# A change to a kernel

A Trainium2 kernel in raw Bass. Each change is traced through the code before it is run; then its result is given, and at the end why.

## The inputs

From the reference program:

~~~python
kernel_name = 'mk_decoder_postln_d1_seqx_r4_cb35d7'
~~~

The reference program's inputs, by name, type and shape:

~~~text
x: float32 [4, 1024, 256]
ctx_1024: float32 [4, 64, 256]
L0_attn_W_in: float32 [512, 256]
L0_attn_conv_w: float32 [256, 1, 5]
L0_attn_conv_b: float32 [256]
L0_attn_a_param: float32 [256]
L0_attn_W_out: float32 [256, 256]
L0_attn_ln_w: float32 [256]
L0_attn_ln_b: float32 [256]
L0_xattn_Wq: float32 [256, 256]
L0_xattn_Wk: float32 [256, 256]
L0_xattn_Wv: float32 [256, 256]
L0_xattn_gru_wih: float32 [768, 256]
L0_xattn_gru_whh: float32 [768, 256]
L0_xattn_gru_bih: float32 [768]
L0_xattn_gru_bhh: float32 [768]
L0_xattn_slot_norm_w: float32 [256]
L0_xattn_input_norm_w: float32 [256]
L0_ffn_gate_w: float32 [8, 256]
L0_ffn_expert_w: float32 [8, 256, 256]
~~~

## The kernel

This version passes the check below. Parts that the changes do not touch are left out, as marked.

~~~python
from contextlib import ExitStack
import concourse.bass as bass
from concourse import mybir
ALU = mybir.AluOpType
ACT = mybir.ActivationFunctionType
F32 = mybir.dt.float32
F32R = mybir.dt.float32r
I32 = mybir.dt.int32
AX_X = mybir.AxisListType.X
P = 128
BANK = 512
EPS_LN = 1e-5
EPS_RMS = 1e-6
EPS_ATTN = 1e-6
B = 4
ITERS = 3
RSQRT_SEED = 0x5F3759DF
PASSES = ((0, 0), (1, 0), (0, 1))
def decoder_layer(nc, x, xT, ctxT, vecs, w_inT, w_outT, wq, wkT, wvT, wihT, whhT, gateT, expertT,
                  lnw, lnb, ident_in, order_in, out, x1_dram):
    TOK, D = x.shape
    M = ctxT.shape[1] // B
    T = TOK // B
    C = D // P
    J = T // BANK
    TJ = BANK // P
    NT = T // P
    G3 = wihT.shape[1]
    E = gateT.shape[1]
# ... lines 30 to 34 left out
    U = J * C
    SCALE = float(D) ** -0.5
    ROW = D + 2
    REGION = P + TOK
# ... lines 39 to 41 left out
    TG = 3
# ... lines 43 to 45 left out
    assert C == 2 and J == 2 and TJ == 4 and 2 * M == P and vecs.shape[2] == NV
# ... lines 47 to 50 left out
    rows = nc.dram_tensor("sorted_rows", (E * REGION + P, ROW), F32, kind="Internal").ap()
    ew_dram = nc.dram_tensor("expert_plus", (D, E * D), F32, kind="Internal").ap()
    pads = rows[0:E * REGION].rearrange("(e r) d -> r e d", e=E)[0:P]
# ... lines 54 to 58 left out
    with root:
        def space(stack, side=None):
            def sb(name, shape, dt=F32):
                return stack.enter_context(nc.sbuf_tensor(name, shape, dt, side=side))
            return sb
        def sem(name):
            return root.enter_context(nc.semaphore(name))
        sb = space(root)
        psum = root.enter_context(nc.psum_tensor("psum", [P, 8, BANK], F32))
        alias = ExitStack()
        sba = space(alias)
        early_hi = sba("early_hi", [P, C * B * T])
        early_lo = sba("early_lo", [P, C * B * T + 2 * C * HALO])
        alias.close()
        slots = [sb("slots_hi", [P, C, B, T], F32R), sb("slots_lo", [P, C, B, T], F32R)]
        sb("slots_end", [P, 2 * C * HALO])
        full = sb("slots_full", [P, C, B, T])
# ... lines 76 to 85 left out
        s_hi, s_lo, sq_done, ssum_done = sem("s_hi"), sem("s_lo"), sem("sq_done"), sem("ssum_done")
# ... lines 87 to 117 left out
        x1_T, x1_ev, x1_hi, x1_lo = sem("x1_T"), sem("x1_ev"), sem("x1_hi"), sem("x1_lo")
# ... lines 119 to 121 left out
        ctx_sq, ctx_ms, ctx_act, ctx_n = sem("ctx_sq"), sem("ctx_ms"), sem("ctx_act"), sem("ctx_n")
        kv_scaled, neg_set = sem("kv_scaled"), sem("neg_set")
        k_mm, k_ev, v_mm, v_ev = sem("k_mm"), sem("k_ev"), sem("v_mm"), sem("v_ev")
        fold_mm, fold_ev = sem("fold_mm"), sem("fold_ev")
        vp_mm, vp_hi, vp_sub, vp_lo = sem("vp_mm"), sem("vp_hi"), sem("vp_sub"), sem("vp_lo")
        wh_hi, wh_lo = sem("wh_hi"), sem("wh_lo")
        bias_set = sem("bias_set")
        score_mm, topped, exped, inverted = sem("score_mm"), sem("topped"), sem("exped"), sem("inverted")
        stack_hi, stack_lo, d_mm, d_ln, d_rd = sem("stack_hi"), sem("stack_lo"), sem("d_mm"), sem("d_ln"), sem("d_rd")
        attn_done, at_hi, at_lo = sem("attn_done"), sem("at_hi"), sem("at_lo")
# ... lines 132 to 137 stand in the diff
        x1_in3 = [sem(f"x1_in3_{r}") for r in range(2)]
        e_half, s_half = sem("e_half"), sem("s_half")
        w_add, w_mid, d_dve, ew_in = sem("w_add"), sem("w_mid"), sem("d_dve"), sem("ew_in")
        corner_set, plus_out = sem("corner_set"), sem("plus_out")
        tile_mm, score_ev, row_ev, sq_ev = sem("tile_mm"), sem("score_ev"), sem("row_ev"), sem("sq_ev")
        route, rank_mm, dest_step, send_set = (
            sem("route"), sem("rank_mm"), sem("dest_step"), sem("send_set"))
        row_out = [sem(f"row_out_{g}") for g in range(5)]
        tab, base_set, more_set = sem("tab"), sem("base_set"), sem("more_set")
        gat_in = [sem(f"gat_in_{r}") for r in range(4)]
# ... lines 148 to 165 left out
        sbo("before_sums", [P, 2, T])
        stack_f = sbo("stack_f", [P, T])
# ... lines 168 to 170 left out
        inv = sb4("inv", [P, T])
        sc = sb4("sc", [P, T])
        stack = [sb4(f"stack{i}", [P, T], F32R) for i in range(2)]
# ... lines 174 to 177 left out
        at = [sb4(f"at{i}", [P, T], F32R) for i in range(3)]
# ... lines 179 to 192 left out
        Z_B, XN_B, S_B = 2, 5, 6
        TURNS = (0, 4, 1)
        PAIRS = ITERS * 2
        QU = 2 * U
        NB = 2 * J
        LAST = PAIRS - 1
        UL = QU * LAST
# ... lines 200 to 209 left out
        NSOON = 5 * TG
        NE = NSOON // TG
        NLAST = NTL - NSOON
# ... lines 213 to 234 left out
        def part(p):
            if p < NG - 1:
                return p % 2, slice(0, TG)
            return (NG - 1) % 2, slice(0, TG - 1) if p == NG - 1 else slice(TG - 1, TG)
# ... lines 239 to 242 left out
        def r_bank(u):
            return TURNS[2 * u % 3]
        def hn_bank(u):
            return TURNS[(2 * u + 1) % 3]
# ... lines 247 to 252 left out
        def blk(j):
            return slice(j * BANK, (j + 1) * BANK)
        def seq(k, h):
            return 2 * (k % 2) + h
        def place(q):
            return q // U, (q // C) % J, q % C
        def block_of(i):
            return i // J, blk(i % J)
# ... lines 261 to 272 left out
        gates = sb1("gates", [P, 2, C, T])
# ... lines 274 to 288 left out
        oidx = sbg("out_index", [P, 4, TG], I32)
        a_cnt, a_full, a_ends, a_first, a_from, a_rise = (
            sbg(f"soon_{name}", [P, E]) for name in ("cnt", "full", "ends", "first", "from", "rise"))
        a_passed = sbg("soon_passed", [P, NSOON, E])
        a_exp, a_row = sbg("soon_exp", [P, NSOON]), sbg("soon_row", [P, NSOON])
        a_base, a_off = sbg("soon_base", [P, NSOON], I32), sbg("soon_off", [P, NSOON], I32)
        ring.close()
        p2 = ExitStack()
        sb2 = space(p2, "right")
# ... lines 298 to 304 stand in the diff
            return v_ih[b // 2][:, b % 2, w, :]
        HG = G3 // 2
        BM = B * M
        CT = C * T
        H_AT, L_AT = 2 * CT, 2 * CT
        def matrix(flat, at_col, n):
            return flat[:, at_col:at_col + C * n].rearrange("p (c n) -> p c n", c=C)
        def by_tokens(v):
            return v.rearrange("p j (t d) -> p j t d", d=D)
        xF = [matrix(early_hi, CT, T), matrix(early_hi, H_AT + CT, T)]
        cvs = [matrix(early_lo, CT, T), full[:, :, B - 1, :]]
        val = matrix(early_lo, L_AT + CT, T + 2 * HALO)
# ... lines 317 to 326 left out
        GB, VB, OB = 0, 2, 4
        TBS = (6, 7, 0, 1)
        TAPS = K - 1
        H2 = NT // 2
        WINDOWS = ((0, 1, 1, 0), (0, 2, 2, 1), (1, 2, 0, 2), (0, 1, 3, 0), (1, 2, 0, 3), (0, 1, 4, 0), (1, 2, 0, 4))
        FIRST = (0, 1, 3, 5)
        SECOND = (1, 2, 4, 6)
        def turn_bank(i):
            return TBS[i % 4] if i < 2 * H2 else TBS[i % 2]
        def value_bank(i):
            return TBS[i % 2] if i < B else VB + i % 2
        def half(h):
            return slice(h * M, (h + 1) * M)
        def cols_of(j):
            return slice(j * BANK, (j + 1) * BANK)
        def tiles(j):
            return slice(j * TJ, (j + 1) * TJ)
        with nc.Block(no_gpsimd_drain=True) as block:
            @block.sync
            def _(sp):
# ... lines 347 to 359 left out
                def save(b):
                    for j in range(J):
                        sp.wait_ge(x1_ev, H2 * b + H2 // J * (j + 1))
# ... lines 363 to 386 left out
                sp.dma_start(rows[E * REGION:E * REGION + P], pad).then_inc(pad_saved, 16)
# ... lines 388 to 391 left out
                    save(b)
                def load_x1(i):
                    b, cols = block_of(i)
                    if 2 <= i < 6:
                        sp.wait_ge(w_add, i - 1)
                    if i >= 6:
                        sp.wait_ge(w_mid, i - 5)
                    sp.dma_start(x1b[:, i % 2], x1_f[:, :, b, cols]).then_inc(x1_in3[i % 2], 16)
                sp.wait_ge(rc_set, 8)
# ... lines 401 to 411 stand in the diff
                    sp.wait_ge(x1_saved[i], 16 * NB)
                for i in range(NB + 2):
                    load_x1(i)
                sp.wait_ge(tile_mm, 2 * NT)
                sp.wait_ge(plus_out, 16 * (C + 1))
                sp.dma_start(ew, chunks(ew_dram)).then_inc(ew_in, 16)
                for i in range(NB + 2, 2 * NB):
                    load_x1(i)
                def row_of(i):
                    at = a_base[0:1, i:i + 1] if i < NSOON else t_base[0:1, i - NSOON:i - NSOON + 1]
                    return sp.value_load(at)
                def gather(i, at_row, signal):
                    sp.dma_start(gat[:, i % (4 * TG), :], rows[bass.ds(at_row, P), :]).then_inc(signal, 16)
# ... lines 425 to 446 left out
            def _(act):
                def values(b, c):
# ... lines 449 to 458 left out
                    act.activation(cvs[b % 2][:, c, :], val[:, c, 0:T], ACT.Identity, bias=col(c, V_CB),
# ... lines 460 to 466 left out
                def window(w):
                    lo, hi, n1, n2 = WINDOWS[w]
# ... lines 469 to 474 left out
                    act.activation(rss[:, lo:hi], mvs[:, lo:hi, :, 1], ACT.Ln, bias=epsc[:, 2:3]).then_inc(ln_act, 1)
                    act.wait_ge(ln_act, 2 * w + 1)
                    act.activation(rss[:, lo:hi], rss[:, lo:hi], ACT.Exp, scale=-0.5).then_inc(ln_act, 1)
                def first_rows(b, lo=0, hi=NT):
                    act.wait_ge(off1, b + 1)
                    for t in range(lo, hi):
                        act.activation(res[:, b % 2, t, :], res[:, b % 2, t, :], ACT.Identity,
                                       bias=nms[:, 0, t:t + 1], scale=rss[:, 0, t:t + 1]).then_inc(n1_done, 1)
                def second_rows(b, lo=0, hi=NT):
                    act.wait_ge(off2, b + 1)
                    for t in range(lo, hi):
# ... lines 486 to 507 left out
                def keys_values():
# ... lines 509 to 511 left out
                    for c in range(C):
                        act.wait_ge(v_mm, c + 1)
                        twice = psum[:, OB + c, 0:BM].rearrange("p (b h m) -> p b h m", b=B, h=1).broadcast_to(
                            [P, B, 2, M])
# ... lines 516 to 521 left out
                def value_high(i):
                    b, h = i // 2, i % 2
                    act.wait_ge(vp_mm, i + 1)
                    act.activation(vp(0, b)[:, h * HG:(h + 1) * HG], psum[:, value_bank(i), 0:HG],
                                   ACT.Copy).then_inc(vp_hi, 1)
                def value_low(i):
                    b, h = i // 2, i % 2
                    act.wait_ge(vp_sub, i + 1)
                    act.activation(vp(1, b)[:, h * HG:(h + 1) * HG], psum[:, value_bank(i), 0:HG],
                                   ACT.Copy).then_inc(vp_lo, 1)
                def new_slots(b, lo=0, hi=H2):
                    if b == B - 1:
                        act.wait_ge(add_done, NT * B)
                    for q in range(lo, hi):
# ... lines 536 to 540 left out
                        act.activation(slots[0][:, :, b, tok_cols], turned, ACT.Copy).then_inc(x1_hi, 1)
# ... lines 542 to 549 left out
                def spread_roots(f, bank):
# ... lines 551 to 553 left out
                    act.activation(pair_banks(inv), psum[:, bank:bank + J, :], ACT.Copy).then_inc(rstd_done, 1)
# ... lines 555 to 618 left out
                def rms(f):
                    act.wait_ge(ss_mm, NB * (f - 1))
# ... lines 621 to 639 left out
                def r_gate(k, q):
                    c, u = q % C, QU * k + q
                    act.wait_ge(r_mm, u + 1)
                    if u > 2:
                        act.wait_ge(s_dve, u - 2)
                    act.activation(X(u), psum[:, r_bank(u), :], ACT.Sigmoid,
                                   bias=brz[:, c, 0:1]).then_inc(r_act, 1)
                def n_gate(k, q):
                    c, u = q % C, QU * k + q
                    act.wait_ge(t2_dve, u + 1)
                    act.activation(X(u), X(u), ACT.Tanh, bias=col(c, V_BIH + 2)).then_inc(n_act, 1)
                def z_gate(k, q):
                    c, u = q % C, QU * k + q
                    act.wait_ge(z_mm, u + 1)
                    if u > 2:
                        act.wait_ge(s_dve, u - 2)
                    act.activation(Z(u), psum[:, Z_B + u % 2, :], ACT.Sigmoid,
                                   bias=brz[:, c, 1:2]).then_inc(z_act, 1)
                def squares(k, m):
                    h, j = m // J, m % J
                    act.wait_ge(s_dve, QU * k + C * (m + 1))
                    act.wait_ge(ssum_done, NB * k + m)
                    act.activation(sqb[:], full[:, :, seq(k, h), blk(j)], ACT.Square).then_inc(sq_done, 1)
# ... lines 663 to 740 left out
                for k in range(1, LAST):
# ... lines 742 to 775 left out
                    if not later:
                        act.wait_ge(d_mm, PAIRS)
                        act.wait_ge(at_lo, 2 * PAIRS)
# ... lines 779 to 834 left out
            def _(pool):
                def add_bias(b):
                    for q in range(H2):
                        j, a = 2 * q // TJ, 2 * q % TJ
                        part = xts[b][:, j, a:a + 2, :]
                        pool.wait_ge(res_done, H2 * b + q + 1)
# ... lines 841 to 854 left out
                pool.memset(val[:, :, HALO + T:], 0.0).then_inc(consts_set, 1)
# ... lines 856 to 871 left out
                def difference(k, q):
# ... lines 873 to 879 left out
                    pool.tensor_tensor(DF(u), full[:, c, seq(k, h), blk(j)], X(u), ALU.subtract).then_inc(d_pool, 1)
                def add_squares(k, m):
                    n = NB * k + m
                    if m == 2:
                        pool.wait_ge(at_lo, 2 * k + 3)
                    pool.wait_ge(sq_done, n + 1)
                    if k > 0:
                        pool.wait_ge(ss_mm, NB * k)
                    pool.tensor_tensor(ssb[:, m, :], sqb[:, 0, :], sqb[:, 1, :], ALU.add).then_inc(ssum_done, 1)
                def low(k, m, c):
                    h, j = m // J, m % J
                    b = seq(k, h)
                    pool.wait_ge(s_hi, NB * k + m + 1)
                    last = pool.tensor_tensor(slots[1][:, c, b, blk(j)], full[:, c, b, blk(j)],
                                              slots[0][:, c, b, blk(j)].bitcast(F32), ALU.subtract)
                    if c == C - 1:
                        last.then_inc(s_lo, 1)
                def add_x1(i):
                    b, cols = block_of(i)
                    pool.wait_ge(x1_in3[i % 2], 16 * (i // 2 + 1))
                    pool.wait_ge(s_dve, UL - QU + C * (i + 1))
# ... lines 901 to 987 left out
            def _(pe):
                def project(b, lo=0, hi=C):
                    pe.wait_ge(x_in[b % 2], 16 * (b // 2 + 1))
                    for c in range(lo, hi):
                        n = C * b + c
                        for bank, done, free, at_col in ((VB, val_mm, val_ev, D + c * P), (GB, gate_mm, gate_ev, c * P)):
                            if n == 0 and bank == GB:
                                pe.wait_ge(g1_in, 16)
                            for j in range(J):
# ... lines 997 to 1000 left out
                                for k in range(C):
                                    last = pe.matmul(psum[:, bank + j, :], wi[:, k, at_col:at_col + P],
                                                     xF[b % 2][:, k, cols_of(j)], start=k == 0, stop=k == C - 1)
                                last.then_inc(done, 1)
                def output(b, lo=0, hi=NT):
# ... lines 1006 to 1008 left out
                    for t in range(lo, hi):
                        q = t // 2
                        if t % 2 == 0 and H2 * b + q > 1:
                            pe.wait_ge(res_done, H2 * b + q - 1)
                        if b == 1 and t == 0:
                            pe.wait_ge(v_ev, C)
                        for k in range(C):
                            last = pe.matmul(psum[:, OB + q % 2, (t % 2) * D:(t % 2 + 1) * D],
                                             gates[:, b % 2, k, t * P:(t + 1) * P], wo[:, k, :],
                                             start=k == 0, stop=k == C - 1)
                        last.then_inc(out_mm, 1)
                def transposes(b, lo=0, hi=NT):
# ... lines 1021 to 1024 left out
                    for t in range(lo, hi):
# ... lines 1026 to 1033 left out
                        for c in range(C):
                            at_col = c * D + (t % 2) * P
                            last = pe.matmul(psum[:, turn_bank(i), at_col:at_col + P],
                                             res[:, b % 2, t, c * P:(c + 1) * P], ident[:], is_transpose=True,
                                             start=t % 2 == 0 and c == 0, stop=b > 1, skip_group_check=True)
                        last.then_inc(x1_T, 1)
                def low_parts(b):
                    for q in range(H2):
                        i = H2 * b + q
                        pe.wait_ge(x1_hi, i + 1)
                        pe.matmul(psum[:, turn_bank(i), :].rearrange("p (c n) -> p c n", c=C), neg[:],
                                  slots[0][:, :, b, 2 * q * P:2 * (q + 1) * P], start=False, stop=True,
                                  skip_group_check=True).then_inc(x1_rest, 1)
                def context_square():
                    pe.wait_ge(ctx_sq, 1)
                    for c in range(C):
                        last = pe.matmul(psum[:, TBS[1], 0:BM], mean_f[:], kT[:, c, :], start=c == 0, stop=c == C - 1)
                    last.then_inc(ctx_ms, 1)
                def keys_and_values():
                    pe.wait_ge(ctx_n, C)
                    pe.wait_ge(kv_scaled, 2 * C)
                    pe.wait_ge(res_done, H2)
                    for banks, w, done in ((TBS, wk_r, k_mm), ((OB, OB + 1), wv_r, v_mm)):
                        for c in range(C):
                            for k in range(C):
                                last = pe.matmul(psum[:, banks[c], 0:BM], w[:, k, c * P:(c + 1) * P], cx[:, k, :],
                                                 start=k == 0, stop=k == C - 1)
                            last.then_inc(done, 1)
                def folded():
                    pe.wait_ge(k_ev, C)
                    pe.wait_ge(wq_in, 16)
                    for c in range(C):
                        for k in range(C):
                            last = pe.matmul(psum[:, TBS[c], 0:BM], wq_r[:, k, c * P:(c + 1) * P], kT[:, k, :],
                                             start=k == 0, stop=k == C - 1)
                        last.then_inc(fold_mm, 1)
                def value_input(i):
# ... lines 1071 to 1080 left out
                    for k in range(C):
                        last = pe.matmul(psum[:, value_bank(i), 0:HG], v_sb[:, k, b].rearrange("p h m -> p (h m)"),
                                         wih_r[:, k, h * HG:(h + 1) * HG], start=k == 0, stop=k == C - 1)
                    last.then_inc(vp_mm, 1)
                def value_rest(i):
                    b, h = i // 2, i % 2
                    pe.wait_ge(vp_hi, i + 1)
                    pe.matmul(psum[:, value_bank(i), 0:HG], neg[:], vp(0, b)[:, h * HG:(h + 1) * HG],
                              start=False, stop=True, skip_group_check=True).then_inc(vp_sub, 1)
                def spread(f, bank):
                    pe.wait_ge(rr_act, 4 * f + 4)
                    if f == 0:
                        pe.wait_ge(res_done, H2 * (B - 1))
                    else:
                        pe.wait_ge(x1_hi, H2 * B)
                    for t in range(NT):
                        for h in range(2):
                            root = rrs[:, 2 * f + h, t:t + 1].broadcast_to([P, M])
                            last = pe.matmul(psum[half(h), bank + t // TJ, t % TJ * P:(t % TJ + 1) * P], root, ident[:],
                                             start=True, stop=True)
                    last.then_inc(rr_mm, 1)
                def half_scores(f, bank):
                    for j in range(J):
                        for c in range(C):
                            for h in range(2):
                                b = seq(f, h)
                                last = pe.matmul(psum[half(h), bank + j, :], fold[:, c, b, :],
                                                 full[:, c, b, cols_of(j)], start=c == 0, stop=c == C - 1)
                        last.then_inc(score_mm, 1)
                def first_scores(f, bank):
                    pe.wait_ge(fold_ev, C)
                    pe.wait_ge(x1_ev, 2 * H2 * (f + 1))
                    pe.wait_ge(rstd_done, f + 1)
                    if f == 0:
                        pe.wait_ge(x1_low, H2 + 2)
                    half_scores(f, bank)
                def first_sums():
                    pe.wait_ge(stack_lo, 1)
                    for j in range(J):
                        for h in range(2):
                            mine = half(h)
                            last = pe.matmul(psum[mine, S_B + j, :], ones_h[mine, mine].bitcast(F32),
                                             stack_f[mine, cols_of(j)], start=True, stop=True)
                    last.then_inc(d_mm, 1)
                def first_hidden(q, gate, bank):
                    if gate == 0:
                        pe.wait_ge(x1_low, 2 * H2 - 1 + q)
# ... lines 1128 to 1131 left out
                    pairs = [(wh[w][:, i, gate * D + c * P:gate * D + (c + 1) * P], slots[d][:, i, seq(0, h), blk(j)])
# ... lines 1133 to 1179 left out
                def mean_squares(f):
                    pe.wait_ge(ssum_done, NB * (f - 1))
                    pe.wait_ge(d_ln, f)
                    for j in range(J):
                        for h in range(2):
                            pe.matmul(psum[half(h), S_B + j, :], mean_f[:, 0:M], ssb[:, J * h + j, :],
                                      start=True, stop=True).then_inc(ss_mm, 1)
                def scores(f):
                    pe.wait_ge(s_dve, QU * (f - 1))
                    pe.wait_ge(ss_ln, f - 1)
                    half_scores(f, S_B)
                def sums(f):
                    pe.wait_ge(stack_lo, f + 1)
                    for j in range(J):
                        for d in range(2):
                            last = pe.matmul(psum[:, S_B + j, :], ones_h[:], stack[d][:, blk(j)],
                                             start=d == 0, stop=d == 1)
                    last.then_inc(d_mm, 1)
                def gate_mean():
                    pe.wait_ge(gw_in, 16 * (C + 1))
                    pe.wait_ge(d_ln, PAIRS)
                    for c in range(C):
                        last = pe.matmul(psum[:, S_B, 0:E], mean_f[:], eyeg[:, c, P:P + E], start=c == 0, stop=c == C - 1)
                    last.then_inc(g_mean, 1)
                def token_bank(n):
# ... lines 1205 to 1211 left out
                    if n == 30:
                        pe.wait_ge(r_act, UL + QU)
                    if n == 31:
                        pe.wait_ge(t2_dve, UL + QU)
                def token_part(n, c):
                    return psum[:, BANK_OF[n], c * CW:(c + 1) * CW]
                def token_cols(n, w):
                    return slice((n % w) * P, (n % w + 1) * P)
                def token_tile(n):
# ... lines 1221 to 1229 left out
                    for c in range(C):
                        last = pe.matmul(token_part(n, c), full[:, c, b, token_cols(n, NT)], eyeg[:, c, :],
                                         start=True, stop=True)
                    last.then_inc(tile_mm, 1)
                def late_input(n):
# ... lines 1235 to 1237 left out
                    for c in range(C):
                        pe.matmul(token_part(n, c), x1b[:, i % 2, c, token_cols(n, TJ)], eyeg[:, c, :],
                                  start=c == 0, stop=False, skip_group_check=True)
                def late_slots(n):
                    b, i = n // NT, n // TJ
                    for c in range(C):
                        if c == 0:
                            pe.wait_ge(s_dve, UL + QU - 1)
                        elif n % TJ < TJ // 2:
                            pe.wait_ge(s_half, 1)
                        else:
                            pe.wait_ge(s_dve, UL + QU)
                        last = pe.matmul(token_part(n, c), full[:, c, b, token_cols(n, NT)], eyeg[:, c, :],
                                         start=False, stop=True, skip_group_check=True)
                    last.then_inc(tile_mm, 1)
                def ranks(g):
                    n = GROUPS[g][1]
                    pe.wait_ge(route, 7 * (g + 1))
                    if RANK_AFTER[g] is None:
                        pe.wait_ge(t_dve, UL + QU - 1)
# ... lines 1258 to 1266 left out
                def unit(k, q, between=None):
                    h, j, c = place(q)
                    b, u = seq(k, h), QU * k + q
                    between = between or {}
                    begun, late = u < 2, u == QU
                    def hidden(gate):
                        return [(wh[w][:, i, gate * D + c * P:gate * D + (c + 1) * P], slots[d][:, i, b, blk(j)])
                                for i in range(C) for w, d in PASSES]
                    def update(gate):
                        return [(vp(w, b)[:, gate * D + c * P:gate * D + (c + 1) * P],
                                 at[(2 * k + h) % 3][:, blk(j)]) for w in range(2)]
                    def run(bank, pairs, start=True, stop=True):
                        for i, (w, d) in enumerate(pairs):
                            last = pe.matmul(psum[:, bank, :], w, d, start=start and i == 0,
                                             stop=stop and i == len(pairs) - 1, skip_group_check=begun or late)
                        return last
                    if u > 1:
                        pe.wait_ge(t_dve, u - 1)
                    if u == QU:
                        pe.wait_ge(x1_lo, H2)
                    if u == QU + U:
                        pe.wait_ge(x1_lo, 2 * H2)
                    if q == 0 and k > 1:
                        pe.wait_ge(s_hi, NB * (k - 1))
                        pe.wait_ge(s_lo, NB * (k - 1))
                    if not begun:
                        run(r_bank(u), hidden(0), stop=False)
                    if late:
                        pe.wait_ge(r_act, u)
                        run(hn_bank(u), hidden(2)).then_inc(hn_mm, 1)
                        pe.wait_ge(z_act, u - 1)
                        run(Z_B + u % 2, hidden(1), stop=False)
                    if q % U == 0:
                        pe.wait_ge(at_lo, 2 * k + h + 1)
                    run(r_bank(u), update(0), start=False).then_inc(r_mm, 1)
                    if "R" in between:
                        between["R"]()
                    if not late:
                        if u > 0:
                            pe.wait_ge(r_act, u)
                        else:
                            pe.wait_ge(res_done, H2 * B)
                        run(hn_bank(u), hidden(2)).then_inc(hn_mm, 1)
                    if "HN" in between:
                        between["HN"]()
                    if u > 0:
                        pe.wait_ge(t2_dve, u)
                    run(XN_B, update(2)).then_inc(xn_mm, 1)
                    if "XN" in between:
                        between["XN"]()
                    if u > 1:
                        pe.wait_ge(z_act, u - 1)
                    if not begun and not late:
                        run(Z_B + u % 2, hidden(1), stop=False)
# ... lines 1321 to 1326 stand in the diff
                        pe.wait_ge(gat_first[t], 16)
                    elif t == 0:
                        pe.wait_ge(gat_in[g % 4], 16 * TG * len([o for o in range(g % 4, g + 1, 4) if o != NE]))
                    if i == 0:
                        pe.wait_ge(t_dve, UL + QU)
                    elif i < NSOON:
                        pe.wait_ge(turn_ev, i)
                    else:
                        pe.wait_ge(base_set, 2)
                        pe.wait_ge(turn_ev, i - 1)
                    for c in range(C):
                        last = pe.transpose(turned(i)[:, c * P:(c + 1) * P],
                                            gat[:, i % (4 * TG), c * P:(c + 1) * P], ident[:])
                    last.then_inc(turn_mm, 1)
                def offset_of(i):
# ... lines 1342 to 1345 left out
                    at = a_off[0:1, i:i + 1] if i < NSOON else t_off[0:1, i - NSOON:i - NSOON + 1]
                    return pe.value_load(at)
                def expert(i, off):
                    pe.wait_ge(turn_ev, i + 1)
                    if i == 0:
                        pe.wait_ge(ew_in, 16)
                        pe.wait_ge(z_act, UL + QU - 1)
                    if i == 1:
                        pe.wait_ge(z_act, UL + QU)
# ... lines 1355 to 1362 left out
                    for c in range(C):
                        last = pe.matmul(expert_out(i), wT[:, i % TG, c, :], ew[:, c, bass.ds(off, D)],
                                         start=c == 0, stop=c == C - 1)
                    last.then_inc(y_mm, 1)
                unit(0, 0)
                unit(0, 1, {"R": lambda: transposes(2, TJ, NT)})
                unit(0, 2, {"XN": lambda: transposes(B - 1, 0, TJ)})
                unit(0, 3, {"XN": lambda: transposes(B - 1, TJ, NT)})
                unit(0, 4, {"R": lambda: spread(1, S_B)})
                first_scores(1, S_B)
# ... lines 1373 to 1389 stand in the diff
                            token_tile(n)
                    return run_tiles
                def ranks_then(g, n):
                    def both():
                        ranks(g)
                        token_tile(n)
                    return both
                gate_mean()
                unit(LAST - 1, 7, {"XN": tiles_after(0, 1)})
                token_tile(2)
                unit(LAST, 0, {"R": tiles_after(3), "HN": tiles_after(4), "XN": tiles_after(5)})
                token_tile(6)
                unit(LAST, 1, {"R": tiles_after(7), "HN": tiles_after(8), "XN": tiles_after(9)})
                token_tile(10)
                unit(LAST, 2, {"R": ranks_then(0, 11), "HN": tiles_after(12), "XN": tiles_after(13)})
                token_tile(14)
                unit(LAST, 3, {"R": tiles_after(15), "HN": tiles_after(16), "XN": tiles_after(17)})
                token_tile(18)
                unit(LAST, 4, {"R": ranks_then(1, 19), "XN": tiles_after(20)})
                token_tile(21)
                token_tile(22)
                unit(LAST, 5, {"R": tiles_after(23), "ZH": lambda: ranks(2)})
                unit(LAST, 6, {"XN": tiles_after(24)})
                token_tile(25)
                unit(LAST, 7, {"R": tiles_after(26), "HN": tiles_after(27)})
# ... lines 1415 to 1435 left out
            def _(dve):
                def tap_step(b, c, i):
# ... lines 1438 to 1441 left out
                    dve.scalar_tensor_tensor(out=cvs[b % 2][:, c, :], in0=val[:, c, i + 1:i + 1 + T],
# ... lines 1443 to 1447 left out
                def scan(b, c):
# ... lines 1449 to 1457 left out
                    dve.tensor_tensor_scan(out=gates[:, b % 2, c, :], data0=acol[:, c:c + 1].broadcast_to([P, T]),
                                           data1=cvs[b % 2][:, c, :], initial=0.0, op0=ALU.mult,
                                           op1=ALU.add).then_inc(scanned, 1)
                def residual_part(b, q):
# ... lines 1462 to 1469 left out
                    dve.wait_ge(res_done, H2 * b + q + 1)
                    for t in (2 * q, 2 * q + 1):
                        dve.bn_stats(st6[:, t, :], res[:, b % 2, t, :]).then_inc(bn1, 1)
                    if q == H2 - 1:
# ... lines 1474 to 1476 left out
                def residual(b):
                    for q in range(H2):
                        residual_part(b, q)
                def offsets(w):
                    lo, hi, n1, n2 = WINDOWS[w]
# ... lines 1482 to 1492 left out
                def lows(b, lo=0, hi=H2):
                    for q in range(lo, hi):
                        i = H2 * b + q
                        tok_cols = slice(2 * q * P, 2 * (q + 1) * P)
                        dve.wait_ge(x1_hi, i + 1)
                        dve.tensor_tensor(slots[1][:, :, b, tok_cols], full[:, :, b, tok_cols],
                                          slots[0][:, :, b, tok_cols].bitcast(F32), ALU.subtract).then_inc(x1_lo, 1)
                def second(b, lo=0, hi=J):
                    for j in range(lo, hi):
# ... lines 1502 to 1506 left out
                        dve.wait_ge(xb_done, H2 * b + H2 // J * (j + 1))
# ... lines 1508 to 1511 left out
                    if hi == J:
# ... lines 1513 to 1515 left out
                def hidden_parts():
                    dve.wait_ge(w2_in, 16)
                    dve.tensor_copy(wh[0][:], whh_r).then_inc(wh_hi, 1)
                    dve.wait_ge(wh_hi, 1)
                    dve.tensor_tensor(wh[1][:], whh_r, wh[0][:].bitcast(F32), ALU.subtract).then_inc(wh_lo, 1)
# ... lines 1521 to 1542 left out
                def first_attention(h):
                    mine, other = half(h), half(1 - h)
                    dve.tensor_copy(at[h][mine, :], sc[mine, :]).then_inc(at_hi, 1)
                    dve.wait_ge(at_hi, h + 1)
                    dve.tensor_tensor(at[h][other, :], sc[mine, :], at[h][mine, :].bitcast(F32),
                                      ALU.subtract).then_inc(at_lo, 1)
# ... lines 1549 to 1597 left out
                def tops(f):
                    dve.wait_ge(rstd_done, f + 1)
                    dve.wait_ge(at_lo, 2 * f)
# ... lines 1601 to 1620 left out
                def spread_attention(f, h):
                    n = 2 * f + h
                    a = at[n % 3]
                    mine, other = half(h), half(1 - h)
                    if n > 2:
                        dve.wait_ge(z_mm, U * (n - 2))
                    dve.tensor_copy(a[mine, :], sc[mine, :]).then_inc(at_hi, 1)
                    dve.wait_ge(at_hi, n + 1)
                    dve.tensor_tensor(a[other, :], sc[mine, :], a[mine, :].bitcast(F32),
                                      ALU.subtract).then_inc(at_lo, 1)
                def hidden_part(k, q):
                    c, u = q % C, QU * k + q
                    dve.wait_ge(r_act, u + 1)
                    dve.wait_ge(hn_mm, u + 1)
                    dve.scalar_tensor_tensor(out=X(u), in0=psum[:, hn_bank(u), :], scalar=col(c, V_BHH + 2), in1=X(u),
                                             op0=ALU.add, op1=ALU.mult).then_inc(t_dve, 1)
                def input_part(k, q):
                    u = QU * k + q
                    dve.wait_ge(t_dve, u + 1)
                    dve.wait_ge(xn_mm, u + 1)
                    dve.tensor_tensor(X(u), psum[:, XN_B, :], X(u), ALU.add).then_inc(t2_dve, 1)
                def candidate(k, q):
                    hidden_part(k, q)
                    input_part(k, q)
                def mix(k, q, between=None):
                    h, j, c = place(q)
                    u = QU * k + q
                    if k == LAST and q > 2:
                        dve.wait_ge(n_act, u + 1)
                        dve.tensor_tensor(DF(u), full[:, c, seq(k, h), blk(j)], X(u), ALU.subtract).then_inc(d_dve, 1)
# ... lines 1651 to 1655 left out
                    dve.wait_ge(z_act, u + 1)
                    if q == 0 and k < 2:
                        dve.wait_ge(x1_saved[k], 16 * NB)
                    dve.tensor_tensor(Z(u), Z(u), DF(u), ALU.mult).then_inc(e_dve, 1)
                    dve.wait_ge(e_dve, u + 1)
                    dve.tensor_tensor(full[:, c, seq(k, h), blk(j)], X(u), Z(u), ALU.add).then_inc(s_dve, 1)
                def mix_last(between):
# ... lines 1663 to 1670 left out
                    dve.wait_ge(z_act, u + 1)
                    first, second = slice(0, BANK // 2), slice(BANK // 2, BANK)
                    dve.tensor_tensor(Z(u)[:, first], Z(u)[:, first], DF(u)[:, first], ALU.mult).then_inc(e_half, 1)
                    dve.wait_ge(e_half, 1)
                    dve.tensor_tensor(state[:, first], X(u)[:, first], Z(u)[:, first], ALU.add).then_inc(s_half, 1)
# ... lines 1676 to 1678 left out
                def high(k, m):
                    h, j = m // J, m % J
                    dve.wait_ge(s_dve, QU * k + C * (m + 1))
                    dve.tensor_copy(slots[0][:, :, seq(k, h), blk(j)],
                                    full[:, :, seq(k, h), blk(j)]).then_inc(s_hi, 1)
# ... lines 1684 to 1741 left out
                def add_block(i):
                    b, cols = block_of(i)
                    dve.wait_ge(x1_in3[i % 2], 16 * (i // 2 + 1))
                    dve.wait_ge(s_dve, UL - QU + C * (i + 1))
# ... lines 1746 to 1802 left out
                def last_climbs(link):
                    both = [P, 2, NLAST, E]
                    link(dve.tensor_tensor(
                        climbs, passed.rearrange("p (a i) e -> p a i e", a=1).broadcast_to(both),
                        rises.rearrange("p a (i e) -> p a i e", i=1).broadcast_to(both), ALU.mult))
# ... lines 1808 to 1858 left out
                candidate(0, 0)
                second(3, 1, 2)
                offsets(6)
                candidate(0, 1)
                settle(0, 0)
                first_attention(1)
                candidate(0, 2)
                settle(0, 1)
                lows(2, 0, H2 // 2)
                candidate(0, 3)
                settle(0, 2)
                lows(2, H2 // 2, H2)
                candidate(0, 4)
                settle(0, 3)
                tops(1)
                candidate(0, 5)
                weights(1)
                settle(0, 4)
                candidate(0, 6)
                settle(0, 5)
                attention(1)
                spread_attention(1, 0)
                candidate(0, 7)
                settle(0, 6)
                for k in range(1, LAST):
                    later = k + 2 < PAIRS
                    candidate(k, 0)
                    settle(k - 1, QU - 1)
                    if k == 1:
                        lows(B - 1, 0, H2 // 2)
                    candidate(k, 1)
# ... lines 1890 to 1900 stand in the diff
                    settle(k, 3)
                    candidate(k, 5)
                    settle(k, 4)
                    candidate(k, 6)
                    settle(k, 5)
                    attention(k + 1)
                    if not later:
                        gate_centre()
                    spread_attention(k + 1, 0)
                    candidate(k, 7)
                    if not later:
                        spread_attention(LAST, 1)
# ... lines 1913 to 1916 left out
                settle(LAST - 1, QU - 1)
# ... lines 1918 to 2055 left out
def kernel(x, ctx_1024, L0_attn_W_in, L0_attn_conv_w, L0_attn_conv_b, L0_attn_a_param, L0_attn_W_out, L0_attn_ln_w,
# ... lines 2057 to 2065 left out
    rows = x_.reshape(-1, d)
# ... lines 2067 to 2095 left out
~~~

## The check

Each version is built for the chip and then run in the instruction-level simulator with its race detector on. The run must end, and the outputs must be finite and agree with the reference within bounds. A version can fail by a data race, a semaphore race, a deadlock, NaN or inf, wrong values, a read of memory that it has not written, or a refusal by the build. The simulator fills memory that was never written with NaN and refuses most reads of bytes that still belong to an earlier tile.

## Change 1, to the kernel above

~~~diff
--- before.py
+++ after.py
@@ -132,6 +132,8 @@
         r_mm, hn_mm, xn_mm, z_mm = sem("r_mm"), sem("hn_mm"), sem("xn_mm"), sem("z_mm")
         r_act, z_act, n_act, t_dve, t2_dve = sem("r_act"), sem("z_act"), sem("n_act"), sem("t_dve"), sem("t2_dve")
         d_pool, e_dve, s_dve = sem("d_pool"), sem("e_dve"), sem("s_dve")
+        low_rows = sem("low_rows")
+        at_copied = [sem(f"at_copied_{h}") for h in range(2)]
         ss_mm, ss_ln, rstd_done = sem("ss_mm"), sem("ss_ln"), sem("rstd_done")
         rc_set, gw_in, g_mean, g_set = (
             sem("rc_set"), sem("gw_in"), sem("g_mean"), sem("g_set"))
@@ -298,7 +300,8 @@
         wh = [sb2(f"w_hh{i}", [P, C, G3], F32R) for i in range(2)]
         fold = sb2("fold", [P, C, B, M])
         neg = sb2("neg", [P, P], F32R)
-        sb2("value_place", [P, 3 * C * B * M - P])
+        at_x = sb2("at_copy", [P, T], F32R)
+        sb2("value_place", [P, 3 * C * B * M - P - T])
         v_ih = [sb2(f"v_ih_pair{i}", [P, 2, 2, G3], F32R) for i in range(2)]
         brz = sb2("brz", [P, C, 2])
         def vp(w, b):
@@ -401,11 +404,25 @@
                 for c in range(C):
                     sp.dma_start(corner[:, c], corners(expertT, c), allow_slow_non_contiguous=True).then_inc(gw_in, 16)
                 sp.dma_start(eyeg[:, :, P:P + E], chunks(gateT)).then_inc(gw_in, 16)
+                def copy_attention(k, h):
+                    n = 2 * k + h
+                    sp.wait_ge(at_hi, n + 1)
+                    if k > 1:
+                        sp.wait_ge(z_mm, U * (n - 1))
+                    sp.dma_start(at_x[half(1 - h), :].bitcast(F32),
+                                 at[n % 3][half(h), :].bitcast(F32)).then_inc(at_copied[h], 16)
+                copy_attention(1, 0)
                 sp.dma_start(ew_dram, expertT).then_inc(plus_out, 16)
                 sp.wait_ge(plus_out, 16)
+                copy_attention(1, 1)
+                copy_attention(2, 0)
                 sp.wait_ge(corner_set, 1)
                 for c in range(C):
                     sp.dma_start(corners(ew_dram, c), corner[:, c], allow_slow_non_contiguous=True).then_inc(plus_out, 16)
+                copy_attention(2, 1)
+                for k in range(3, LAST):
+                    for h in range(2):
+                        copy_attention(k, h)
                 sp.wait_ge(ss_mm, NB * (PAIRS - 2))
                 sp.wait_ge(ssum_done, NB * (PAIRS - 2))
                 for i in range(2):
@@ -1321,6 +1338,133 @@
                     if "ZH" in between:
                         between["ZH"]()
                     run(Z_B + u % 2, update(1), start=False).then_inc(z_mm, 1)
+                def both(lows, highs):
+                    low = high = None
+                    for i in range(max(len(lows), len(highs))):
+                        if i < len(lows):
+                            bank, w, d, start = lows[i]
+                            low = pe.matmul(psum[:, bank, :], w, d, start=start, stop=False, skip_group_check=True)
+                        if i < len(highs):
+                            bank, w, d, start = highs[i]
+                            high = pe.matmul(psum[:, bank, :], w, d, start=start, stop=True, skip_group_check=True)
+                    return low, high
+                def split_unit(k, q, before, between=None, last=False):
+                    h, j, c = place(q)
+                    b, u = seq(k, h), QU * k + q
+                    n_split = u - QU
+                    between = between or {}
+                    r, hn, z, a = r_bank(u), hn_bank(u), Z_B + u % 2, at[(2 * k + h) % 3]
+                    lo, hi = half(0), half(1)
+                    x_before, z_before = before
+                    def cols(gate):
+                        return slice(gate * D + c * P, gate * D + (c + 1) * P)
+                    def hidden(bank, gate, rows):
+                        return [(bank, wh[w][rows, i, cols(gate)], slots[d][rows, i, b, blk(j)],
+                                 rows == lo and (i, w, d) == (0, 0, 0)) for i in range(C) for w, d in PASSES]
+                    def update(bank, gate, rows, with_low):
+                        first = [(bank, vp(0, b)[rows, cols(gate)], a[rows, blk(j)], rows == lo and gate == 2)]
+                        high_part = a if rows == half(h) else at_x
+                        return first + [(bank, vp(1, b)[rows, cols(gate)], high_part[rows, blk(j)], False)][0:with_low]
+                    r_hid, hn_lo = hidden(r, 0, lo), hidden(hn, 2, lo)
+                    r_hi, hn_hi = hidden(r, 0, hi) + update(r, 0, hi, 0), hidden(hn, 2, hi)
+                    nz = len(z_before)
+                    swapped = q == 0
+                    if u == QU + U:
+                        pe.wait_ge(x1_lo, 2 * H2)
+                    if q == 0:
+                        pe.wait_ge(s_hi, NB * (k - 1))
+                        pe.wait_ge(s_lo, NB * (k - 1))
+                    if swapped:
+                        pe.wait_ge(r_act, u)
+                        one, two = hn_lo, r_hid
+                    else:
+                        pe.wait_ge(t_dve, u - 1)
+                        one, two = r_hid, hn_lo
+                    if x_before:
+                        pe.wait_ge(low_rows, 4 * n_split - 5)
+                    low, high = both(one[0:2], x_before)
+                    if x_before:
+                        high.then_inc(xn_mm, 1)
+                        pe.wait_ge(low_rows, 4 * n_split - 4)
+                    low, high = both(one[2:], z_before[0:4])
+                    if swapped:
+                        low.then_inc(low_rows, 1)
+                        pe.wait_ge(t_dve, u - 1)
+                        low, high = both(two[0:nz - 4], z_before[4:])
+                        two = two[nz - 4:]
+                        high.then_inc(z_mm, 1)
+                    if q % U == 0:
+                        pe.wait_ge(at_lo, 2 * k + h + 1)
+                    if q % U == 0 or u == QU + 1:
+                        pe.wait_ge(at_copied[h], 16 * k)
+                    if not swapped:
+                        low, high = both(update(r, 0, lo, 1), z_before[4:6])
+                        low.then_inc(low_rows, 1)
+                        pe.wait_ge(r_act, u)
+                        low, high = both(two[0:max(nz - 6, 1)], z_before[6:])
+                        two = two[max(nz - 6, 1):]
+                        if z_before:
+                            high.then_inc(z_mm, 1)
+                    if "R" in between:
+                        between["R"]()
+                    if swapped:
+                        pe.wait_ge(low_rows, 4 * n_split - 3)
+                        two = two + update(r, 0, lo, 1)
+                        highs, rest = hn_hi + r_hi, ()
+                        n = len(two)
+                        low, high = both(two, hn_hi[0:n])
+                        low.then_inc(low_rows, 1)
+                        highs = hn_hi[n:]
+                    else:
+                        pe.wait_ge(low_rows, 4 * n_split - 3)
+                        n = len(two)
+                        low, high = both(two, r_hi[0:n])
+                        low.then_inc(low_rows, 1)
+                        highs = r_hi[n:]
+                    if last:
+                        low, high = both([], highs)
+                        high.then_inc(r_mm, 1)
+                        pe.wait_ge(low_rows, 4 * n_split - 2)
+                        low, high = both([], hn_hi)
+                        high.then_inc(hn_mm, 1)
+                        pe.wait_ge(t2_dve, u)
+                        for w in range(2):
+                            mm = pe.matmul(psum[:, XN_B, :], vp(w, b)[:, cols(2)], a[:, blk(j)], start=w == 0,
+                                           stop=w == 1, skip_group_check=True)
+                        mm.then_inc(xn_mm, 1)
+                        pe.wait_ge(z_act, u - 1)
+                        pairs = [(wh[w][:, i, cols(1)], slots[d][:, i, b, blk(j)]) for i in range(C) for w, d in PASSES]
+                        pairs = pairs + [(vp(w, b)[:, cols(1)], a[:, blk(j)]) for w in range(2)]
+                        for i, (w, d) in enumerate(pairs):
+                            mm = pe.matmul(psum[:, z, :], w, d, start=i == 0, stop=i == len(pairs) - 1,
+                                           skip_group_check=True)
+                        mm.then_inc(z_mm, 1)
+                        return [], []
+                    pe.wait_ge(t2_dve, u)
+                    low, high = both(update(XN_B, 2, lo, 0), highs[0:1])
+                    low.then_inc(low_rows, 1)
+                    highs = highs[1:]
+                    if swapped and not highs:
+                        high.then_inc(hn_mm, 1)
+                    if "XN" in between:
+                        between["XN"]()
+                    pe.wait_ge(z_act, u - 1)
+                    z_lo = hidden(z, 1, lo) + update(z, 1, lo, u % 2)
+                    n = len(highs)
+                    low, high = both(z_lo[0:n], highs)
+                    if swapped:
+                        if n:
+                            high.then_inc(hn_mm, 1)
+                        pe.wait_ge(low_rows, 4 * n_split - 2)
+                        low, high = both(z_lo[n:], r_hi)
+                        high.then_inc(r_mm, 1)
+                    else:
+                        high.then_inc(r_mm, 1)
+                        pe.wait_ge(low_rows, 4 * n_split - 2)
+                        low, high = both(z_lo[n:], hn_hi)
+                        high.then_inc(hn_mm, 1)
+                    low.then_inc(low_rows, 1)
+                    return update(XN_B, 2, hi, 1), hidden(z, 1, hi) + update(z, 1, hi, 1 - u % 2)
                 def turn(i):
                     g, t = i // TG, i % TG
                     if g == NE:
@@ -1373,17 +1517,20 @@
                 unit(0, 5)
                 unit(0, 6, {"XN": lambda: sums(1)})
                 unit(0, 7)
+                rest = [], []
                 for k in range(1, LAST):
-                    unit(k, 0)
-                    unit(k, 1)
-                    unit(k, 2, {"HN": lambda: mean_squares(k + 1)})
-                    scores(k + 1)
-                    unit(k, 3)
-                    unit(k, 4)
-                    unit(k, 5, {"XN": lambda: sums(k + 1)})
-                    unit(k, 6)
+                    if k == 1:
+                        unit(k, 0)
+                    else:
+                        rest = split_unit(k, 0, rest)
+                    rest = split_unit(k, 1, rest)
+                    rest = split_unit(k, 2, rest, {"R": lambda: mean_squares(k + 1)})
+                    rest = split_unit(k, 3, rest, {"R": lambda: scores(k + 1)})
+                    rest = split_unit(k, 4, rest)
+                    rest = split_unit(k, 5, rest, {"XN": lambda: sums(k + 1)})
+                    rest = split_unit(k, 6, rest, last=k + 2 == PAIRS)
                     if k + 2 < PAIRS:
-                        unit(k, 7)
+                        rest = split_unit(k, 7, rest)
                 def tiles_after(*these):
                     def run_tiles():
                         for n in these:
@@ -1890,11 +2037,11 @@
                     settle(k, 0)
                     if k == 1:
                         lows(B - 1, H2 // 2, H2)
+                    spread_attention(k, 1)
                     candidate(k, 2)
-                    spread_attention(k, 1)
                     settle(k, 1)
+                    candidate(k, 3)
                     tops(k + 1)
-                    candidate(k, 3)
                     settle(k, 2)
                     candidate(k, 4)
                     weights(k + 1)
~~~

### Trace

1. The diff, hunk by hunk.
 - Adds semaphores `low_rows`, `at_copied[0..1]`.
 - Carves `at_x` [P, T] F32R out of `value_place`.
 - SP queue: adds `copy_attention(k, h)` for k = 1..4, among the `plus_out` DMAs.
 - PE: adds `both` and `split_unit`, which cut 128-row products into rows 0-63 and 64-127 in banks 0, 4, 1 (r/hn), 5 (xn), 2/3 (z).
 - PE loop: units 9 to 38 become split units; `mean_squares` moves to unit 2 "R", `scores` to unit 3 "R".
 - DVE: `spread_attention(k,1)` moves before `candidate(k,2)`, `tops(k+1)` after `candidate(k,3)`.

2. Space. 3·C·B·M = 1536 elements was 128 (`neg`) + 1408; now it is 128 + 1024 + 384 = 1536. `v_ih` does not move. Three semaphores are added; the total cannot be formed from these lines.

3. Do the split products give the same sum? `at[n%3]` holds the high part in half(h) and the low part in half(1-h). `vp(0,b)` multiplies both halves. `vp(1,b)` is used once: r on low rows, xn on high rows, z on `u % 2` for low and `1 - u % 2` for high, so exactly one of them. It meets the high part, from `a` where rows == half(h), else from `at_x[half(1-h)]`. Only v_low times a_low is dropped, which is second order. Operand pairs start at the same partition, 0 or 64.

4. Start flags. `rows == lo and (i,w,d) == (0,0,0)` gives one start for r, hn and z; xn starts at `rows == lo and gate == 2`. High rows never start, so they accumulate.

5. Row tiles sharing a bank. The Trainium skill's PSUM page says that two TensorE writes from different row tiles into one bank collide. Question: is every low group complete before its high group? Each split unit but the last (u=38) increments `low_rows` four times, and unit n = u-8 starts at 4(n-1).
 - u=9, n=1, not swapped: r low gives 1; wait 4n-3 = 1 precedes `r_hi`. hn low gives 2; wait 2 precedes `hn_hi`. xn low gives 3, z low 4.
 - u=10, n=2: wait 4n-5 = 3 before xn high, 4n-4 = 4 before z high. Both match.
 - u=16, n=8, swapped: entry 28; waits 27 and 28; hn low gives 29; wait 29 before `hn_hi`; r low gives 30; wait 30 before `r_hi`.
 - u=38, n=30: first two increments give 117 and 118, waited on as 117 and 118. xn and z then use full rows.
 The count closes.

6. Do interleaved lists share a bank? Pairs are r with xn, r with z(u-1), hn with z(u-1), hn with r, xn with r or hn, z with r or hn. All differ. The rotation index of r(u) is 2u; its bank was last hn(u-2), covered by `t_dve >= u-1`. hn(u) reuses r(u-1), covered by `r_act >= u`. xn is covered by `t2_dve >= u`, z by `z_act >= u-1`. For u=9: r bank 0 was hn(7), `t_dve >= 8`; hn bank 4 was also free of hn(7), and `r_act >= 9` covers the rotation rule. Correction to that last item: hn(9) has index 19, bank 4, last used by r(8), index 16, residue 1, so exactly the `r_act >= 9` case.

7. List lengths, so that no `None` gets an increment. Prior z high is 7 or 8 long. Not swapped: `two` loses 1 or 2 of 6, leaving 5 or 4; `r_hi` is 7, leaving 2 or 3, then 1 or 2 after the xn piece; `high.then_inc(r_mm)` has an instruction. At u=9, `max(nz-6, 1)` is 1 and the `if z_before` guards the increment. Swapped: the prior u is odd, nz = 7; `two` becomes 3+2 = 5; `hn_hi` leaves 1, which runs beside xn, and `not highs` fires hn_mm. With n = 0 no second increment occurs. hn_mm is raised once.

8. Circular waits from delayed xn and z. xn(u) is signalled early in unit u+1, behind `t_dve >= u` or, swapped, `r_act >= u+1`; neither needs t2(u). z(u) is signalled behind `r_act >= u+1`, which of unit u's products needs only r(u). Unit u+1 needs t2(u) only after xn(u) was signalled. DVE `candidate(u+1)` before `settle(u)` needs the beginning of unit u+2, whose predecessors need z_act of u-1 only. No cycle.

9. `mean_squares` at unit 2 "R" now precedes r_mm and hn_mm of that unit, and `sums` at unit 5 "XN" precedes r_mm of unit 5. Could ScalarE's squares or exponentials stand behind `r_gate` of the same unit? DVE's side is fine: settle(k-1,7) follows candidate(k,0), and weights(k+1) follows candidate(k,4), whose xn is signalled early in unit 5. The ScalarE loop order is in lines left out. No printed line shows a cycle; this stays open.

10. `scores` at unit 3 "R" comes after xn and z of unit 2, with everything that the former place had. `tops` after `candidate(k,3)` waits on `at_lo 2(k+1)`, met by the earlier spread.

11. `at_x` overwrites. Copy n waits `at_hi >= n+1`, so its source is written, and for k > 1 `z_mm >= 4(n-1)`, so units of n-2 that read the same half are done. k=2, h=0: n=4, z_mm 12 covers units 8 to 11. k=4, h=1: n=9, z_mm 32 covers units 28 to 31. First writes reuse the old value region; `at_hi >= 3` follows candidate(0,6) on DVE, itself behind unit 0's matmuls, which are behind the value products. Later tenants of those bytes are not printed.

12. Readers of `at_x`. `at_copied[h] >= 16*k` at u=9, q=4 and q=0; the k-th copy of parity h raises it to 16k. A separate semaphore per h, with the next copy behind z_mm of units that waited, satisfies the DMA page's warning against two DMAs in flight on one semaphore. `spread_attention` n+3 rewrites the source after `z_mm >= 4(n+1)`, which implies the copy landed.

13. SP order. copy(1,0) needs spread(1,0), made during k=0; copy(2,1) stands behind `corner_set`, whose setter is unprinted, but its gw_in inputs are already issued. x1 loads follow copy(4,1), needing z_mm 32, signalled in unit 32; their users wait s_dve 34 or more. `bitcast(F32)` on both DMA sides avoids the cast that a float32r destination would force on HWDGE.

14. Weighing. Counts, banks and lifetimes close. The open points are the ScalarE queue order against the moved `mean_squares` and `sums`, and the tenants of the carved region. The riskiest new access is the low/high row pair in one bank, closed by `pe.wait_ge(low_rows, 4 * n_split - 3)` and its siblings. The forecast is a pass, with deadlock the main residual.

Verdict before the run: it passes the check (chance of passing: 73 in 100).

### Result

The version passed the check.

## Why change 1 passed

A near version deadlocked:

~~~text
DeadlockException: Deadlock detected!
simulate(): machine quiescent with 42 timeline(s) still parked — deadlock:
  core 0 I-122: parked on SemWait { wait: SyncWait { sync_type: semaphore, id: 184, ant_name: Some("at_hi"), wait_mode: sem_ge_imm, wait_value: Some(6), wait_reg: None }, receive_overhead_ns: 0 }
  core 0 I-1815: parked on SemWait { wait: SyncWait { sync_type: semaphore, id: 192, ant_name: Some("n_act"), wait_mode: sem_ge_imm, wait_value: Some(17), wait_reg: None }, receive_overhead_ns: 8 }
[cut]
~~~

From that version to this one:

~~~diff
--- before.py
+++ after.py
@@ -1445,4 +1445,6 @@
                     low.then_inc(low_rows, 1)
                     highs = highs[1:]
+                    if swapped and not highs:
+                        high.then_inc(hn_mm, 1)
                     if "XN" in between:
                         between["XN"]()
~~~

The easiest place to break is the `hn_mm` signal in a swapped split unit (`q == 0`, first at u=16).

There z_before has 7 entries, so `two` keeps 3 of 6 and gains 2. Of the 6 entries of `hn_hi`, 5 run beside them. The sixth runs beside the single xn low matmul, which empties `highs`. The later `if n:` then sees n = 0 and signals nothing, so only `if swapped and not highs:` / `high.then_inc(hn_mm, 1)` reports hn(16).

The near version lacks those two lines. `hn_mm` stays at 16 while `hidden_part(2, 0)` waits for 17, so t_dve and t2_dve stay at 16. PE stops in unit 17 at `pe.wait_ge(t2_dve, u)` before it can signal `hn_mm` again.

The message fits. `n_act` 17 is unit 16's tanh. `at_hi` 6 is SP's `copy_attention(2, 1)`, whose `spread_attention(2, 1)` stands behind `candidate(2, 0)` on the vector queue. Both are likely downstream of the missing count; the printed part does not name `hn_mm`.

The deciding rule comes from the code: a `wait_ge` passes only if the increments printed for it reach its value.

The trace in hindsight. Step 7 decided it. It counted the swapped lists, found that one `hn_hi` entry is left beside xn, and saw that `not highs` is what raises `hn_mm`, with no second increment at n = 0. Step 5's `low_rows` values (27, 28, 29, 30 at u=16; 117, 118 at u=38) recount correctly.



Step 9 left the ScalarE order open, step 11 the later tenants of the `at_x` bytes, and step 13 the setter of `corner_set`. All three rest on left-out lines. The pass settles them for the simulator only; the low/high row-tile ordering on a chip was not run.

To carry over. When two matmul lists are interleaved and a completion increment hangs on the last piece, compute the list lengths for every variant of the unit and check that the increment fires exactly once, also where the leftover list is empty.
